# A change to a kernel

A Trainium2 kernel in Tile for eight cores. Each change is traced through the code before it is run; then its result is given, and at the end why.

## The inputs

From the reference program:

~~~python
kernel_name = 'mk_flamingo_gated_d1_seqx_r4_95759a'
_drawn_inputs = setup_float32
def setup_float32(seed: int=0):
    np.random.seed(seed)
    _w = jnp.asarray
    def _rec_inputs():
        import jax
        import jax.numpy as jnp
        _rk = jax.random.key(0)
        x = 7.22e-05 + 1 * jax.random.normal(jax.random.fold_in(_rk, 1), (16, 128, 512), jnp.float32)
        _lenS = 128 - jax.random.randint(jax.random.fold_in(_rk, 7), (16,), 0, max(1, 128 // 4) + 1, jnp.int32)
        _lenS2 = 128 - jax.random.randint(jax.random.fold_in(_rk, 8), (16,), 0, max(1, 128 // 4) + 1, jnp.int32)
        _ctx_2048P = jax.random.normal(jax.random.fold_in(_rk, 11), (16, 16, 512), jnp.float32)
        _ctx_2048c = jax.random.dirichlet(jax.random.fold_in(_rk, 511), 0.3 * jnp.ones((16,), jnp.float32), (16, 128))
        _ctx_2048t = jnp.einsum('bsk,bkd->bsd', _ctx_2048c, _ctx_2048P)
        _ctx_2048t = _ctx_2048t * jax.lax.rsqrt(jnp.mean(jnp.square(_ctx_2048t)) + 1e-12) * 0.953939
        ctx_2048 = 4.13588e-05 + 0.999923 * (_ctx_2048t + 0.3 * jax.random.normal(jax.random.fold_in(_rk, 611), (16, 128, 512), jnp.float32))
        _g = jax.random.normal(jax.random.fold_in(_rk, 9001), (2, 1), jnp.float32)
        _g = jnp.sign(_g) * jnp.maximum(jnp.abs(_g), 1.0) + (_g == 0) * 1.0
        g_xattn = _g[0]
        g_ffn = _g[1]
        return (x, ctx_2048, g_xattn, g_ffn)
    x, ctx_2048, g_xattn, g_ffn = _rec_inputs()
    def _L0_xattn_setup():
        import jax, jax.numpy as jnp
        import numpy as np
        N_HEAD = 8
        key = jax.random.key(0)
        k1, k2, k3 = jax.random.split(key, 3)
        b, d, m = (4, 256, 512)
        c, n = (256, 512)
        q = jax.random.normal(k1, (b, d, m), dtype=jnp.float32)
        k = jax.random.normal(k2, (d // d * b, d, n), dtype=jnp.float32).reshape(b, d, n)
        v = jax.random.normal(k3, (b, c, n), dtype=jnp.float32)
        return {'q': q, 'k': k, 'v': v}
    _L0_xattn_all = _L0_xattn_setup()
    _L0_xattn_in = {k: v for k, v in _L0_xattn_all.items() if k in ()}
    del _L0_xattn_all
    def _L0_ffn_setup():
        import jax, jax.numpy as jnp
        import numpy as np
        B, S, H, E = (4, 512, 512, 8)
        key = jax.random.key(0)
        k_x, k_wg, k_w, k_b = jax.random.split(key, 4)
        x = jax.random.normal(k_x, (B, S, H), dtype=jnp.float32)
        wg = jax.random.normal(k_wg, (H, E), dtype=jnp.float32) * (1.0 / np.sqrt(H))
        W = jax.random.normal(k_w, (E, H, H), dtype=jnp.float32) * (1.0 / np.sqrt(H))
        b = jax.random.normal(k_b, (E, H), dtype=jnp.float32) * 0.01
        return {'x': x, 'wg': wg, 'W': W, 'b': b}
    _L0_ffn_all = _L0_ffn_setup()
    _L0_ffn_in = {k: v for k, v in _L0_ffn_all.items() if k in ('wg', 'W', 'b')}
    del _L0_ffn_all
    return {'x': x, 'ctx_2048': ctx_2048, 'g_xattn': g_xattn, 'g_ffn': g_ffn, 'L0_ffn_wg': _L0_ffn_in['wg'], 'L0_ffn_W': _L0_ffn_in['W'], 'L0_ffn_b': _L0_ffn_in['b']}
def setup_float32(seed=0):
    import zlib
    import numpy as np
    out = dict(_drawn_inputs(seed))
    spreads = {}
    factors = {'L0_ffn_b': 8.0}
    for name, (base, spread) in spreads.items():
        noise = np.random.default_rng([zlib.crc32(name.encode()), seed]).standard_normal(out[name].shape)
        drawn = base * np.exp(spread * noise) if base else spread * noise
        out[name] = jnp.asarray(drawn.astype(out[name].dtype))
    for name, factor in factors.items():
        out[name] = (out[name] * factor).astype(out[name].dtype)
    return out
def setup_inputs():
    return {k: jnp.asarray(v).astype(jnp.bfloat16) for k, v in setup_float32(0).items()}
~~~

## The kernel

This version passes the check below.

~~~python
import math
import concourse.bass as bass
from concourse import mybir
from concourse.masks import make_identity
ALU = mybir.AluOpType
ACTF = mybir.ActivationFunctionType
AX = mybir.AxisListType
BF = mybir.dt.bfloat16
F32 = mybir.dt.float32
U32 = mybir.dt.uint32
GROUPS = [list(range(8))]
SHARD = ("core_a", "core_b", "hbm")
def input_shard_spec():
    return {
        "x": (SHARD, None, None),
        "ctx_2048": (SHARD, None, None),
        "L0_ffn_W": (SHARD, None, None),
    }
def kernel(tc, ins, outs):
    nc = tc.nc
    x, ctx = ins["x"], ins["ctx_2048"]
    W, wg, bias = ins["L0_ffn_W"], ins["L0_ffn_wg"], ins["L0_ffn_b"]
    gx, gf = ins["g_xattn"], ins["g_ffn"]
    out = outs[0]
    V, G, S, T = nc.vector, nc.gpsimd, nc.scalar, nc.tensor
    with (
        tc.sbuf_pool(name="const", bufs=1) as cp,
        tc.sbuf_pool(name="work", bufs=2) as wp,
        tc.sbuf_pool(name="probs", bufs=3) as pp,
        tc.psum_pool(name="ps_s3", bufs=1) as ps3,
        tc.psum_pool(name="ps_s2", bufs=1) as ps2,
        tc.psum_pool(name="ps_a", bufs=1) as psa,
        tc.psum_pool(name="ps_o", bufs=1) as pso,
        tc.psum_pool(name="ps_x", bufs=1) as psx,
    ):
        x0 = [cp.tile([128, 512], BF, name=f"x0{b}") for b in range(2)]
        kk = [cp.tile([128, 512], BF, name=f"kk{b}") for b in range(2)]
        wsb = cp.tile([128, 4, 512], BF, name="wsb")
        wgs = cp.tile([128, 4, 8], BF, name="wgs")
        bsb = cp.tile([40, 512], BF, name="bsb")
        th_in = cp.tile([128, 2], BF, name="th_in")
        th = cp.tile([128, 2], F32, name="th")
        nc.sync.dma_start(out=x0[0][:], in_=x[0])
        S.dma_start(out=kk[0][:], in_=ctx[0])
        nc.sync.dma_start(out=wsb[:], in_=W[0].rearrange("(c p) h -> p c h", p=128))
        S.dma_start(out=x0[1][:], in_=x[1])
        S.dma_start(out=kk[1][:], in_=ctx[1])
        nc.sync.dma_start(out=wgs[:], in_=wg.rearrange("(c p) e -> p c e", p=128))
        nc.sync.dma_start(out=bsb[32:40, :], in_=bias[:, :])
        nc.sync.dma_start(out=th_in[:, 0:1], in_=gx[None, :].to_broadcast([128, 1]))
        xT = [cp.tile([128, 4, 128], BF, name=f"xT{b}") for b in range(2)]
        vT = [cp.tile([128, 4, 8, 17], BF, name=f"vT{b}") for b in range(2)]
        qh = [[cp.tile([128, 512], BF, name=f"qh{b}{p}") for p in range(2)] for b in range(2)]
        dummy = cp.tile([128, 1], F32, name="dummy")
        pidx = cp.tile([128, 1], mybir.dt.int32, name="pidx")
        par_i = cp.tile([128, 1], mybir.dt.int32, name="par_i")
        mpar = cp.tile([128, 2], F32, name="mpar")
        nhalf = cp.tile([128, 1], F32, name="nhalf")
        ident = cp.tile([128, 128], BF, name="ident")
        avg = cp.tile([128, 128], BF, name="avg")
        sel = cp.tile([8, 8, 128], BF, name="sel")
        ebase = cp.tile([128, 1], F32, name="ebase")
        iota8 = cp.tile([128, 8], F32, name="iota8")
        def consts():
            V.memset(dummy[:], 0.0)
            S.activation(dummy[:], dummy[:], ACTF.Exp)
            G.iota(pidx[:], pattern=[[0, 1]], base=0, channel_multiplier=1)
            G.memset(nhalf[:], -0.5)
            make_identity(nc, ident[:])
            for b in range(2):
                V.memset(vT[b][:, :, :, 16:17], 1.0)
            V.memset(avg[:], 1.0 / 512)
            V.memset(ebase[:], math.e)
            V.tensor_scalar(par_i[:], pidx[:], 4, 1, ALU.logical_shift_right, ALU.bitwise_and)
            V.tensor_copy(mpar[:, 1:2], par_i[:])
            V.tensor_scalar(mpar[:, 0:1], mpar[:, 1:2], -1.0, 1.0, ALU.mult, ALU.add)
        def consts2():
            G.iota(
                iota8[:], pattern=[[1, 8]], base=0, channel_multiplier=0, allow_small_or_imprecise_dtypes=True
            )
            G.memset(sel[:], 0.0)
            G.affine_select(
                out=sel[:], in_=sel[:], pattern=[[-1, 8], [0, 128]], compare_op=ALU.not_equal,
                fill=1.0, base=0, channel_multiplier=1,
            )
            G.dma_start(out=th_in[:, 1:2], in_=gf[None, :].to_broadcast([128, 1]))
        def rstd_of(dst, var_ap, n):
            ve = wp.tile([128, 1], F32, name="ve")
            V.tensor_scalar(ve[:n], var_ap, 1e-5, None, ALU.add)
            G.tensor_tensor(dst, ve[:n], nhalf[:n], ALU.pow)
        stat = {}
        def prep(b):
            st = wp.tile([128, 6], F32, name="bnst")
            V.bn_stats(st[:], x0[b][:])
            ag = cp.tile([128, 2], F32, name=f"bnag{b}")
            V.bn_aggr(ag[:], st[:])
            rs = wp.tile([128, 1], F32, name="rs")
            rstd_of(rs[:], ag[:, 1:2], 128)
            rm = cp.tile([128, 2], F32, name=f"rm{b}")
            V.tensor_scalar(rm[:], mpar[:], rs[:], None, ALU.mult)
            stat[b] = (ag, rm)
        def prep_q(b, p):
            ag, rm = stat[b]
            V.tensor_scalar(qh[b][p][:], x0[b][:], ag[:, 0:1], rm[:, p : p + 1], ALU.subtract, ALU.mult)
        def tr_v(b):
            tv = psx.tile([128, 4, 128], BF, name="xx")
            for c in range(4):
                T.transpose(tv[:, c], kk[b][:, c * 128 : (c + 1) * 128], ident[:])
            V.tensor_copy(vT[b][:, :, :, 0:16], tv[:].rearrange("p c (h r) -> p c h r", h=8))
        def tr_x(b):
            tx = psx.tile([128, 4, 128], BF, name="xx")
            for c in range(4):
                T.transpose(tx[:, c], x0[b][:, c * 128 : (c + 1) * 128], ident[:])
            V.tensor_copy(xT[b][:], tx[:])
        wT = cp.tile([128, 4, 512], BF, name="wT")
        wall = cp.tile([128, 8, 2048], BF, name="wall")
        def w_tr(c):
            tw = psx.tile([128, 512], BF, name="xx")
            for o in range(4):
                T.transpose(tw[:, o * 128 : (o + 1) * 128], wsb[:, o, c * 128 : (c + 1) * 128], ident[:])
            V.tensor_copy(wT[:, c], tw[:])
        def w_gather():
            with tc.collective(replica_groups=GROUPS, shared_outs=[wall[:]], sems=1) as cc:
                inc = cc.remote_dma_broadcast_einops(
                    wall[:], wT[:].rearrange("p c o -> p (c o)"), remote_sem=cc.sems[0], repeat="R p f -> S p R f"
                )
                cc.wait_inc(cc.sems[0], inc, acquire=[wall[:]])
        items = [(2 * b + p, c, j) for b in range(2) for p in range(2) for c in range(4) for j in range(4)]
        units, i = [], 0
        while i < 64:
            n = 3 if len(units) % 2 == 0 else 2
            units.append(items[i : i + n])
            i += n
        acc = {}
        def qk_exp(u):
            its = units[u]
            n = 3 if u % 2 == 0 else 2
            sp = (ps3 if u % 2 == 0 else ps2).tile([128, n, 512], F32, name=f"s{n}")
            for k, (g, c, j) in enumerate(its):
                b, p = g // 2, g % 2
                T.matmul(
                    sp[:, k], lhsT=kk[b][32 * j : 32 * j + 32, c * 128 : (c + 1) * 128],
                    rhs=qh[b][p][32 * j : 32 * j + 32, :], start=True, stop=True,
                )
            pr = pp.tile([128, n, 512], BF, name=f"p{n}")
            S.activation(pr[:, : len(its)], sp[:, : len(its)], ACTF.Exp, scale=0.25)
            return pr
        def pv(pr, k, g, c, j):
            b, p = g // 2, g % 2
            if c == 0 and j == 0:
                acc[g] = psa.tile([128, 4, 4, 17], F32, name="acc")
            for mc in range(4):
                T.matmul(
                    acc[g][:, mc, j], lhsT=pr[:, k, mc * 128 : (mc + 1) * 128], rhs=vT[b][:, c, 2 * j + p],
                    start=(c == 0 and j == 0 and mc == 0), stop=(c == 3 and j == 3 and mc == 3),
                    skip_group_check=True,
                )
        def act_tiles(nm, dt):
            return [cp.tile([128, 4, 128], dt, name=f"{nm}{b}") for b in range(2)]
        x1T, x1b = act_tiles("x1T", F32), act_tiles("x1b", BF)
        xh, xl, sq = act_tiles("xh", BF), act_tiles("xl", BF), act_tiles("sq", BF)
        def part(t, p):
            return t[:].rearrange("p a (j q r) -> p q a j r", j=4, q=2)[:, p]
        def post_attn(g):
            b, p = g // 2, g % 2
            a = acc[g]
            rec = wp.tile([128, 4, 4], F32, name="rec")
            V.reciprocal(rec[:], a[:, :, :, 16])
            at = wp.tile([128, 4, 4, 16], F32, name="at")
            V.scalar_tensor_tensor(
                at[:].rearrange("p a j r -> p (a j) r"), a[:, :, :, 0:16].rearrange("p a j r -> p (a j) r"),
                th[:, 0:1], rec[:].rearrange("p a j -> p (a j)").unsqueeze(2).to_broadcast([128, 16, 16]),
                ALU.mult, ALU.mult,
            )
            V.tensor_tensor(part(x1T[b], p), at[:], part(xT[b], p), ALU.add)
            V.tensor_copy(part(x1b[b], p), part(x1T[b], p))
        def center(g):
            b, p = g // 2, g % 2
            m = psx.tile([128, 4, 16], F32, name="xx")
            for mc in range(4):
                T.matmul(m[:], lhsT=avg[:], rhs=part(x1b[b], p)[:, mc], start=mc == 0, stop=mc == 3)
            xc = wp.tile([128, 4, 4, 16], F32, name="xc")
            V.tensor_tensor(xc[:], part(x1T[b], p), m[:].unsqueeze(1).to_broadcast([128, 4, 4, 16]), ALU.subtract)
            V.tensor_copy(part(xh[b], p), xc[:])
            V.tensor_tensor(part(xl[b], p), xc[:], part(xh[b], p), ALU.subtract)
            V.tensor_tensor(part(sq[b], p), part(xh[b], p), part(xh[b], p), ALU.mult)
        def ffn(b):
            n = 128
            tail = b == 1
            center(2 * b + 1)
            yield 150, 1700, False
            lg = psx.tile([n, 9], F32, name="xx")
            for mc in range(4):
                T.matmul(lg[:, 0:8], lhsT=xh[b][:, mc], rhs=wgs[:, mc], start=mc == 0, stop=False, skip_group_check=True)
                T.matmul(lg[:, 0:8], lhsT=xl[b][:, mc], rhs=wgs[:, mc], start=False, stop=False, skip_group_check=True)
            for mc in range(4):
                T.matmul(lg[:, 8:9], lhsT=sq[b][:, mc], rhs=avg[:, 0:1], start=False, stop=mc == 3, skip_group_check=True)
            rs = wp.tile([n, 1], F32, name="rs2")
            rstd_of(rs[:], lg[:, 8:9], n)
            ls = wp.tile([n, 8], F32, name="ls")
            V.tensor_copy(ls[:], lg[:, 0:8])
            mx = wp.tile([n, 8], F32, name="mx")
            V.max(mx[:], ls[:])
            mi = wp.tile([n, 8], U32, name="mi")
            V.max_index(mi[:], mx[:], ls[:])
            mif = wp.tile([n, 1], F32, name="mif")
            V.tensor_copy(mif[:], mi[:, 0:1])
            ex = wp.tile([n, 8], F32, name="ex")
            sm = wp.tile([n, 1], F32, name="sm")
            if tail:
                nm = wp.tile([n, 1], F32, name="nm")
                V.tensor_scalar(nm[:], mx[:, 0:1], rs[:], -1.0, ALU.mult, ALU.mult)
                S.activation(ex[:], ls[:], ACTF.Exp, bias=nm[:], scale=rs[:], accum_out=sm[:])
            else:
                df = wp.tile([n, 8], F32, name="df")
                V.tensor_scalar(df[:], ls[:], mx[:, 0:1], rs[:], ALU.subtract, ALU.mult)
                G.tensor_tensor(ex[:], ebase[:n].to_broadcast([n, 8]), df[:], ALU.pow)
                V.reduce_sum(sm[:], ex[:], axis=AX.X)
            gt = wp.tile([n, 1], F32, name="gt")
            V.reciprocal(gt[:], sm[:])
            V.tensor_tensor(gt[:], gt[:], th[:n, 1:2], ALU.mult)
            cc = wp.tile([n, 40], BF, name="cc")
            V.memset(cc[:], 0.0)
            V.tensor_scalar(cc[:, 32:40], iota8[:n], mif[:], gt[:], ALU.is_equal, ALU.mult)
            V.tensor_scalar(cc[:, 0:8], cc[:, 32:40], rs[:], None, ALU.mult)
            yield 350, 2500, False
            ct = psx.tile([40, n], BF, name="xx")
            T.transpose(ct[:], cc[:], ident[:n, :n])
            cs = wp.tile([40, n], BF, name="cs")
            V.tensor_copy(cs[:], ct[:])
            yield 80, 400, False
            xm = wp.tile([128, 8, 4, n], BF, name="xm")
            def masks(h):
                mp = psx.tile([128, 4, n], F32, name="xx")
                for e in range(4):
                    T.matmul(mp[:, e], lhsT=sel[:, h * 4 + e], rhs=cs[0:8], start=True, stop=True)
                ms = wp.tile([128, 4, n], BF, name="ms")
                if tail:
                    S.copy(ms[:], mp[:])
                else:
                    V.tensor_copy(ms[:], mp[:])
                for e in range(4):
                    V.tensor_tensor(
                        xm[:, h * 4 + e], xh[b][:], ms[:, e].unsqueeze(1).to_broadcast([128, 4, n]), ALU.mult
                    )
            masks(0)
            yield 400, 900, False
            ov = out.rearrange("(r b) t f -> b t r f", b=2)[b]
            pieces = [(0, 512)] if b == 0 else [(0, 384), (384, 512)]
            ys = []
            for lo, hi in pieces:
                f = hi - lo
                if not tail:
                    o = pso.tile([128, 512], F32, name="o")
                elif lo == 0:
                    o = ps2.tile([128, 2, 512], F32, name="s2")[:, 0, 0:f]
                else:
                    o = ps3.tile([128, 3, 512], F32, name="s3")[:, 0, 0:f]
                for mc in range(lo // 128, hi // 128):
                    T.matmul(
                        o[:, mc * 128 - lo : mc * 128 - lo + 128], lhsT=x1b[b][:, mc], rhs=ident[:],
                        start=mc == lo // 128, stop=False, skip_group_check=True,
                    )
                T.matmul(
                    o[:, 0:f], lhsT=cs[32:40], rhs=bsb[32:40, lo:hi], start=False, stop=False, skip_group_check=True
                )
                if lo == 0:
                    yield 700, 500, False
                    masks(1)
                    yield 400, 0, True
                for e in range(8):
                    for mc in range(4):
                        T.matmul(
                            o[:, 0:f], lhsT=xm[:, e, mc], rhs=wall[:, e, mc * 512 + lo : mc * 512 + hi],
                            start=False, stop=e == 7 and mc == 3, skip_group_check=True,
                        )
                        yield f * 0.52 + 16, 0, True
                y = cp.tile([128, f], BF, name=f"y{b}{lo}")
                if tail:
                    hf = f // 2
                    S.copy(y[:, 0:hf], o[:, 0:hf])
                    V.tensor_copy(y[:, hf:f], o[:, hf:f])
                else:
                    V.tensor_copy(y[:], o[:, 0:f])
                ys.append((y, lo, hi))
            evs = [cp.tile([128, 8, hi - lo], BF, name=f"ev{b}{lo}") for _, lo, hi in ys]
            with tc.collective(replica_groups=GROUPS, shared_outs=[ev[:] for ev in evs], sems=len(ys)) as cc2:
                incs = [
                    cc2.remote_dma_broadcast_einops(ev[:], y[:], remote_sem=sem, repeat="R p f -> S p R f")
                    for ev, (y, lo, hi), sem in zip(evs, ys, cc2.sems)
                ]
                for ev, (y, lo, hi), sem, inc in zip(evs, ys, cc2.sems, incs):
                    cc2.wait_inc(sem, inc, acquire=[ev[:]])
                    nc.sync.dma_start(out=ov[:, :, lo:hi], in_=ev[:])
            yield 0, 0, True
        class Task:
            def __init__(self, gen, ready):
                self.gen, self.ready, self.bulk = gen, ready, False
        def once(fn, cost):
            fn()
            yield cost, 0, False
        back = []
        def step_back(t, bulk_ok):
            for task in list(back):
                if task.ready > t or (task.bulk and not bulk_ok):
                    continue
                try:
                    cost, delay, task.bulk = next(task.gen)
                except StopIteration:
                    back.remove(task)
                    return 0.0
                task.ready = t + cost + delay
                return cost
            return None
        PE, ACT, DVE, POOL = (
            mybir.EngineType.PE, mybir.EngineType.Activation, mybir.EngineType.DVE, mybir.EngineType.Pool,
        )
        nu = len(units)
        prs, pend, exp_end = {}, [], {}
        state = {"pe": 0.0, "hold": 0.0}
        def add(fn, cost, ready):
            back.append(Task(once(fn, cost), ready))
        def qk_step(u):
            warm = any(t.bulk for t in back)
            prs[u] = qk_exp(u)
            state["pe"] += 480 if warm else 645
            exp_end[u] = max(exp_end.get(u - 1, 0.0), state["pe"] + 200) + len(units[u]) * 427 + 50
        def pv_step():
            while pend:
                pr, k, it = pend[0]
                if it[1] == 0 and it[2] == 0 and state["pe"] < state["hold"]:
                    break
                pend.pop(0)
                pv(pr, k, *it)
                state["pe"] += 105
                if it[1] == 3 and it[2] == 3:
                    g = it[0]
                    post_attn(g)
                    state["hold"] = state["pe"] + 800
                    if g % 2 == 0:
                        add(lambda: center(g), 150, state["pe"] + (1700 if g == 0 else 6500))
                    else:
                        back.append(Task(ffn(g // 2), state["pe"] + 1700))
        def settle():
            while back:
                for task in back:
                    task.ready = 0.0
                state["pe"] += step_back(state["pe"], True)
        def fill(until, least):
            n = 0
            while back and (state["pe"] + 100 < until or n < least):
                c = step_back(state["pe"], True)
                if c is None:
                    if least and not any(t.bulk for t in back):
                        least = 0
                    if state["pe"] + 100 >= until:
                        break
                    state["pe"] += 50
                else:
                    n += c > 0
                    state["pe"] += c
        def unit_step(u):
            if u > 0:
                bulk = any(t.bulk for t in back)
                fill(exp_end.get(u - 1, exp_end[min(u - 1, nu - 1)]), 1 if bulk else 0)
                state["pe"] = max(state["pe"], exp_end[u - 1] + 150 if u <= nu else 0)
            if u + 1 < nu:
                qk_step(u + 1)
            if u == 4:
                S.activation(th[:], th_in[:], ACTF.Tanh)
            if 1 <= u <= nu:
                pend.extend((prs[u - 1], k, it) for k, it in enumerate(units[u - 1]))
            pv_step()
        def w_chain():
            for c in range(4):
                w_tr(c)
                yield 430, 700, False
            w_gather()
            yield 0, 0, False
        def late_prep():
            prep(1)
            for p in range(2):
                prep_q(1, p)
        with tc.manual_schedule(engines={PE, ACT, DVE, POOL}):
            consts()
            prep(0)
            prep_q(0, 0)
            tr_v(0)
            qk_step(0)
            unit_step(0)
            consts2()
            back.append(Task(w_chain(), 0))
            add(lambda: (prep_q(0, 1), late_prep()), 0, 1500)
            add(lambda: tr_x(0), 430, 4500)
            for u in range(1, 6):
                unit_step(u)
            settle()
        with tc.manual_schedule(engines={PE, ACT}):
            add(lambda: tr_v(1), 430, 8000)
            add(lambda: tr_x(1), 430, 10000)
            for u in range(6, nu + 1):
                unit_step(u)
            while pend:
                state["pe"] = max(state["pe"], state["hold"])
                pv_step()
            while back:
                c = step_back(state["pe"], True)
                state["pe"] += 50 if c is None else c
~~~

## The check

Each version is built for the chip and then run in the instruction-level simulator with its race detector on. The run must end, and the outputs must be finite and agree with the reference within bounds. A version can fail by a data race, a semaphore race, a deadlock, NaN or inf, wrong values, a read of memory that it has not written, or a refusal by the build. The simulator fills memory that was never written with NaN and refuses most reads of bytes that still belong to an earlier tile. Tile gives a tile its slot at its first write; tiles of one tag take their slots in the order in which the code first writes them, while other ready work may be reordered; a deadlock over slots is found when the kernel is built.

## Change 1, to the kernel above

~~~diff
--- before.py
+++ after.py
@@ -1,4 +1,3 @@
-import math
 import concourse.bass as bass
 from concourse import mybir
 from concourse.masks import make_identity
@@ -59,7 +58,6 @@
         ident = cp.tile([128, 128], BF, name="ident")
         avg = cp.tile([128, 128], BF, name="avg")
         sel = cp.tile([8, 8, 128], BF, name="sel")
-        ebase = cp.tile([128, 1], F32, name="ebase")
         iota8 = cp.tile([128, 8], F32, name="iota8")
         def consts():
             V.memset(dummy[:], 0.0)
@@ -70,7 +68,6 @@
             for b in range(2):
                 V.memset(vT[b][:, :, :, 16:17], 1.0)
             V.memset(avg[:], 1.0 / 512)
-            V.memset(ebase[:], math.e)
             V.tensor_scalar(par_i[:], pidx[:], 4, 1, ALU.logical_shift_right, ALU.bitwise_and)
             V.tensor_copy(mpar[:, 1:2], par_i[:])
             V.tensor_scalar(mpar[:, 0:1], mpar[:, 1:2], -1.0, 1.0, ALU.mult, ALU.add)
@@ -207,15 +204,9 @@
             V.tensor_copy(mif[:], mi[:, 0:1])
             ex = wp.tile([n, 8], F32, name="ex")
             sm = wp.tile([n, 1], F32, name="sm")
-            if tail:
-                nm = wp.tile([n, 1], F32, name="nm")
-                V.tensor_scalar(nm[:], mx[:, 0:1], rs[:], -1.0, ALU.mult, ALU.mult)
-                S.activation(ex[:], ls[:], ACTF.Exp, bias=nm[:], scale=rs[:], accum_out=sm[:])
-            else:
-                df = wp.tile([n, 8], F32, name="df")
-                V.tensor_scalar(df[:], ls[:], mx[:, 0:1], rs[:], ALU.subtract, ALU.mult)
-                G.tensor_tensor(ex[:], ebase[:n].to_broadcast([n, 8]), df[:], ALU.pow)
-                V.reduce_sum(sm[:], ex[:], axis=AX.X)
+            nm = wp.tile([n, 1], F32, name="nm")
+            V.tensor_scalar(nm[:], mx[:, 0:1], rs[:], -1.0, ALU.mult, ALU.mult)
+            S.activation(ex[:], ls[:], ACTF.Exp, bias=nm[:], scale=rs[:], accum_out=sm[:])
             gt = wp.tile([n, 1], F32, name="gt")
             V.reciprocal(gt[:], sm[:])
             V.tensor_tensor(gt[:], gt[:], th[:n, 1:2], ALU.mult)
@@ -246,7 +237,7 @@
             masks(0)
             yield 400, 900, False
             ov = out.rearrange("(r b) t f -> b t r f", b=2)[b]
-            pieces = [(0, 512)] if b == 0 else [(0, 384), (384, 512)]
+            pieces = [(0, 512)] if b == 0 else [(0, 256), (256, 512)]
             ys = []
             for lo, hi in pieces:
                 f = hi - lo
@@ -301,7 +292,7 @@
             yield cost, 0, False
         back = []
         def step_back(t, bulk_ok):
-            for task in list(back):
+            for task in sorted(back, key=lambda q: q.bulk):
                 if task.ready > t or (task.bulk and not bulk_ok):
                     continue
                 try:
@@ -323,7 +314,7 @@
         def qk_step(u):
             warm = any(t.bulk for t in back)
             prs[u] = qk_exp(u)
-            state["pe"] += 480 if warm else 645
+            state["pe"] += 480 if warm or state.get("heat") else 645
             exp_end[u] = max(exp_end.get(u - 1, 0.0), state["pe"] + 200) + len(units[u]) * 427 + 50
         def pv_step():
             while pend:
@@ -332,7 +323,7 @@
                     break
                 pend.pop(0)
                 pv(pr, k, *it)
-                state["pe"] += 105
+                state["pe"] += 100
                 if it[1] == 3 and it[2] == 3:
                     g = it[0]
                     post_attn(g)
@@ -341,6 +332,7 @@
                         add(lambda: center(g), 150, state["pe"] + (1700 if g == 0 else 6500))
                     else:
                         back.append(Task(ffn(g // 2), state["pe"] + 1700))
+                        state["heat"] = g == 1
         def settle():
             while back:
                 for task in back:
@@ -348,20 +340,25 @@
                 state["pe"] += step_back(state["pe"], True)
         def fill(until, least):
             n = 0
-            while back and (state["pe"] + 100 < until or n < least):
-                c = step_back(state["pe"], True)
+            while True:
+                c = step_back(state["pe"], state["pe"] + 100 < until or n < least)
                 if c is None:
-                    if least and not any(t.bulk for t in back):
-                        least = 0
                     if state["pe"] + 100 >= until:
                         break
                     state["pe"] += 50
                 else:
                     n += c > 0
                     state["pe"] += c
+        warm = pso.tile([128, 512], F32, name="o")
+        def heat(n):
+            for _ in range(n):
+                T.matmul(warm[:], lhsT=wT[:, 0, 0:128], rhs=wT[:, 0], start=True, stop=True)
         def unit_step(u):
             if u > 0:
                 bulk = any(t.bulk for t in back)
+                if state.get("heat", 0) and not bulk:
+                    heat(1 + u % 2)
+                    state["pe"] += 300
                 fill(exp_end.get(u - 1, exp_end[min(u - 1, nu - 1)]), 1 if bulk else 0)
                 state["pe"] = max(state["pe"], exp_end[u - 1] + 150 if u <= nu else 0)
             if u + 1 < nu:
~~~

### Trace

1. The hunks in order:
 - `import math`, `ebase` and its memset are removed: a [128,1] F32 const tile and one DVE write.
 - The gate's `if tail` is removed, so both batches use `nm` and `S.activation(... accum_out=sm[:])`. Tag `df`, the Pool `pow` and the DVE `reduce_sum` go.
 - The batch 1 pieces become (0,256),(256,512). This alters the shapes of `y1*` and `ev1*` and the column slices of `o`.
 - `step_back` visits non-bulk tasks first.
 - `qk_step` counts 480 when `heat` is set, and `pv_step` counts 100 per item. `state["heat"] = g == 1` is set when an odd group ends.
 - `fill` loops `while True` and gates bulk tasks by time.
 - `warm = pso.tile([128, 512], F32, name="o")` is new, with `heat(n)` writing it on PE and a call in `unit_step` when no bulk task exists. It touches pool `ps_o`, tag `o`, bufs=1.

2. Does any reader of `ebase`, `math` or `df` remain? The only `ebase` read was the Pool `pow` in the removed branch, and `math.e` appeared only in the removed memset. No dangling name is left.

3. Is the shared softmax right for b=0? `nm` = -(mx·rs), and Exp(rs·ls + nm) equals exp((ls-mx)·rs), which is what the removed branch computed. The scale and bias are [128,1] F32 in SBUF, and the accumulator output sums along the free dimension into `sm`. The operation was already used for b=1. `ls`, `rs` and `nm` are all written before it. Could ACT, in fixed order, block? It waits for DVE on `nm` and `ls`, which wait for `lg` matmuls placed earlier on PE, so no later instruction is needed.

4. Pieces (0,256),(256,512): f=256 each time. For lo=256, `range(2, 4)` writes columns 0:128 and 128:256, with start at mc==2. The bias matmul covers 0:256, `wall` slices are mc*512+256 to mc*512+512, and `hf`=128. The `ev` tiles are [128,8,256] and the DMA goes to `ov[:, :, 256:512]`. All columns are covered once, and each piece fits in one 2 KiB bank.

5. `fill`: with `back` empty, `step_back` returns None, `pe` grows by 50 and the loop breaks at `state["pe"] + 100 >= until`. It ends. A step whose generator stops returns 0.0 and removes the task, so it also makes progress.

6. The heat operands: `wT[:, 0, 0:128]` is [128,128] BF16 and `wT[:, 0]` is [128,512] BF16. The output is 512 F32, one bank. `wT` is written by `w_tr`, and `settle()` drains that task before unit 6, while heat starts only after g==1. The operands are legal and written. PSUM by pool is 3+2+1+1+1 = 8 banks, unchanged because `warm` shares tag `o`.

7. What does sharing the tag imply? `ps_o` has bufs=1. `warm` is first written by the first heat, and ffn(0) later makes `o = pso.tile([128, 512], F32, name="o")`. That `o` gets the slot only when `warm` is released, and a tile's release depends on all its accessors. The question is whether any heat is issued after the first write of `o`.

8. PE is listed in `manual_schedule(engines={PE, ACT})`, so its instruction order is the code's. Heat runs under `if state.get("heat", 0) and not bulk`. The flag becomes True at the end of g=1 and is assigned again only at g=3. The `o` step ends with `yield 700, 500, False`, so ffn(0) is still non-bulk after writing `o`; it turns bulk only after `masks(1)`, at `yield 400, 0, True`.

9. Where do these fall? Item 31 is in unit 12 (items 30-32), handled in unit_step(13). Put exp_end[12]=0. Step 13: pe=150, plus qk 645 gives 795; E13=904, E14=995+1331=2326. After two PV items pe=995, so ffn(0) is ready at 2695 and hold=1795. Item 32 is held.

10. Step 14: heat makes pe 1295, qk 1775, E15=3230; item 32 is still held (1775<1795). Step 15: 2075, idle to 2275, then max with 2476; qk 2956, E16=4561, six PV items give 3556. Step 16: 3856, `center(1)` runs (ready becomes 5706), pe 4006; qk 4486, E17=5590, PV 4686. Step 17: 4986, qk 5466, E18=6997, PV 5766.

11. Step 18: 6066, the gate step runs (ready 8916), pe 6416; qk 6896, E19=8000, PV 7096. Step 19: 7396, qk 7876, E20=9407, PV ends g=2 at 8176. `center(2)` becomes ready only at 14676. Step 20: 8476, qk 8956, E21=10311; item 48 is held until 8976. Step 21: 9256, the `ct` step runs (ready 9736), pe becomes 9557; qk 10037, E22=11642, five items give 10537.

12. Step 22: 10837, `masks(0)` runs (ready 12137), pe 11237; qk 11717, E23=12821, PV 11917. Step 23: heat makes pe 12217, and `fill` runs the `o` step since 12137 ≤ 12217. This writes `o` on PE; ready becomes 13417 and pe 12917. `until` is 11642, so `fill` breaks before `masks(1)`.

13. Step 24 computes `bulk` before its `fill`: the only tasks are ffn(0), non-bulk, and `center(2)`, non-bulk. The flag is still True, because g=3 ends with item 63 in step 26. So `heat(1)` writes `warm` again, after `o` on PE.

14. The cycle: `o`'s first matmul waits for the release of `warm`; that release waits for the heat matmul of step 24; that matmul stands behind `o`'s first matmul on in-order PE. Could small errors in the hand timing avoid it? The gap between the `o` step and `masks(1)` is 1200 in the counted time, while one `fill` window is a few hundred, so the next unit_step always meets the non-bulk state. Steps 25 and 26 leave slack of two more units.

15. Forecast: the softmax, pieces and scheduler edits hold up. The shared single slot of tag `o` closes a wait cycle between `warm` and `o` that no schedule can break, because PE order is pinned. It should be found while slots are assigned in the build, before any value is computed: a deadlock.

Verdict before the run: it deadlocks (chance of passing: 5 in 100).

### Result

The version deadlocked.

~~~text
concourse.bass_interp.DeadlockException: Deadlock detected!
Tile o_730 (needed by I-731, InstMatmult from kernel.py::251) is waiting for a slot of tag 'o' (without tag= or offset=, a tile's tag is its name) of pool 'ps_o' (bufs=1); all of that tag's slots are held by o_164.
If the tiles on a line above must be live at the same time, raise bufs= for their tag or give some of them another tag.
Core 0, ins I-732, InstMatmult from kernel.py::251 deadlocked waiting for instruction I-731, InstMatmult from kernel.py::251 to start in instruction I-732
Core 0, ins I-733, InstMatmult from kernel.py::251 deadlocked waiting for instruction I-732, InstMatmult from kernel.py::251 to start in instruction I-733
Core 0, ins I-735, InstMatmult from kernel.py::255 deadlocked waiting for instruction I-731, InstMatmult from kernel.py::251 to start in instruction I-735
Core 0, ins I-735, InstMatmult from kernel.py::255 deadlocked waiting for instruction I-733, InstMatmult from kernel.py::251 to start in instruction I-735
Core 0, ins I-735, InstMatmult from kernel.py::255 deadlocked waiting for instruction I-734, InstMatmult from kernels/tile_own_3
~~~

## Trying a fix

Steps 7, 8, 13 and 14 already found this: o_164 is `warm`, which holds the one slot of tag 'o' in `ps_o`, and o_730 is the `o` of ffn(0), first written by I-731. Heating must end where `o` is made; all eight PSUM banks are taken.

~~~diff
--- before.py
+++ after.py
@@ -243,4 +243,5 @@
                 f = hi - lo
                 if not tail:
+                    state["heat"] = False
                     o = pso.tile([128, 512], F32, name="o")
                 elif lo == 0:
~~~

The flag is now False before the first matmul into `o`, and only the end of group 1, which lies earlier, sets it to True. Every write of `warm` thus stands before `o` on PE, and its slot can be freed. Later units merely lose their heat matmuls and count 645 unless a bulk task exists. No space is added. The remaining risk is a fault in the shifted order of the late steps, though `center(2)` still precedes ffn(1) in `back`. Chance of passing: 88 in 100.

The patched version passed the check.

The run confirms that the build finds a slot for `o` and that the outputs pass; the patched version was not run on a chip. The patch cures the fault. By the trace's count it gives up one heat matmul, in step 24, and one unit counts 645 instead of 480. "Heating must end where `o` is made" is too strong: a fresh tile of `ps_x` per heat call is another place to mend, not run.

## Why change 1 failed

The rule is Tile's: a slot passes to the next tile of its tag only when the tile that holds it is released, and the release depends on all accessors of that tile, a later write included. With `bufs=1` and PE pinned by `manual_schedule(engines={PE, ACT})`, no write of the old tile may stand behind the new tile's first write. Before the change ffn(0)'s `o` was the only tile of its tag, so it had nothing to wait for.

On a chip. The build stops while the instructions are being ordered, so no program exists and nothing reaches a chip.

On a chip. The build stops while the instructions are being ordered, so no program exists and nothing reaches a chip.

The trace in hindsight. The forecast was right, by the real cause. Step 13, with step 12's count, decided it.

The slack of two units in step 14 is room for a later `o`: had `o` come in step 24 or 25, the flag would still have been True at the next unit's heat. It does not mean that heats follow in steps 25 and 26. By the count, step 23 ends at 12917 + 480 + 300 = 13697; step 24's heat makes it 13997, past 13417, so that `fill` runs `masks(1)`. Step 25 meets a bulk task, and step 24 holds the only heat after `o`.

The start at 150 in step 9 was an assumption about earlier units. The message names the waiting tile and the tile that holds the slot. That a heat stands behind `o` follows from the code, since heats are the only uses of `warm`; the printed lines name neither that heat nor its unit. The patched version passed once the flag was cleared before `o`, which agrees with this; it does not show the unit either.

To carry over. When a change adds a tile to a tag, find the later tile that must take over its slot (with `bufs=1`, the next one). List every read and write of the added tile, including those gated by a flag that is cleared elsewhere. Check that none of them has to wait, through a pinned engine order or through data, for the later tile's first write.
